# A change to a kernel

A Trainium2 kernel in Tile for eight cores. Each change is traced through the code before it is run; then its result is given, and at the end why.

## The inputs

From the reference program:

~~~python
kernel_name = 'mk_flamingo_gated_d2_seqx_r4_cd4c29'
~~~

The reference program's inputs, by name, type and shape, before any split over the cores:

~~~text
x: bfloat16 [1, 2048, 256]
ctx_1024: bfloat16 [1, 1601, 256]
g_xattn: bfloat16 [2]
g_ffn: bfloat16 [2]
L0_xattn_Wq: bfloat16 [256, 256]
L0_xattn_bq: bfloat16 [256]
L0_xattn_Wkv: bfloat16 [256, 512]
L0_xattn_bkv: bfloat16 [512]
L0_xattn_Wo: bfloat16 [256, 256]
L0_xattn_bo: bfloat16 [256]
L0_ffn_weight: bfloat16 [256, 256]
L0_ffn_bias: bfloat16 [256]
L1_xattn_w_q: bfloat16 [256, 1024]
L1_xattn_w_k: bfloat16 [256, 1024]
L1_xattn_w_v: bfloat16 [256, 1024]
L1_xattn_w_o: bfloat16 [1024, 256]
L1_ffn_router_w: bfloat16 [8, 256]
L1_ffn_w1: bfloat16 [8, 256, 512]
L1_ffn_w2: bfloat16 [8, 512, 256]
~~~

## The kernel

This version passes the check below. Lines that stand in the diff are not repeated here, as marked.

~~~python
import math
import ml_dtypes
import numpy as np
import concourse.bass as bass
from concourse import mybir
BF = mybir.dt.bfloat16
F32 = mybir.dt.float32
ACTF = mybir.ActivationFunctionType
ALU = mybir.AluOpType
AX = mybir.AxisListType
GROUPS = [list(range(8))]
NK = 1601
NKT = 13
NKP = 1664
LAST = NK - 12 * 128
EIGHT = ("core_a", "core_b", "hbm")
def input_shard_spec():
    return {
        "L1_xattn_w_k": (None, EIGHT),
        "L1_xattn_w_v": (None, EIGHT),
    }
def _b(a):
    return np.asarray(a, np.float32).astype(ml_dtypes.bfloat16)
def _pieces(v, n):
    out, rest = [], np.asarray(v, np.float64)
    for _ in range(n):
        p = _b(rest).astype(np.float64)
        out.append(p)
        rest = rest - p
    return out
def _tables():
    slopes = np.asarray([2.0 ** (-8.0 * (h + 1) / 16) for h in range(16)], np.float32)
    s1, s2 = _pieces(slopes, 2)
    ident = np.eye(128)
    e0 = np.zeros((128, 128))
    e0[0] = 1.0
    u = np.zeros((128, 4, 16))
    for h in range(16):
        g, r = divmod(h, 4)
# ... lines 40 to 55 stand in the diff
    l = np.arange(256)
    jl = np.arange(128)
    for c in range(8):
        ic = np.maximum(8 * l + c - 447, 0).astype(np.float64)
        q = np.zeros((128, 4, 256))
        for h in range(16):
            g, r = divmod(h, 4)
            b = 32 * r + 16
            q[b, g] = -s1[h]
            q[b + 1, g] = -s2[h]
            q[b + 2, g] = -s1[h]
            q[b + 3, g] = -s2[h]
            a = _pieces((s1[h] + s2[h]) * ic, 3)
            for k in range(3):
                q[b + 4 + k, g] = a[k]
        d = np.zeros((128, 128))
        for ll in range(16):
            v = 2.0 * np.minimum(jl - 8 * ll - c - 1, 0)
            for r in range(4):
                d[32 * r + ll] = v
                d[32 * r + 16 + ll] = v
        per[c, :, :1024] = q.reshape(128, 1024)
        per[c, :, 1024:] = d
# ... lines 79 to 90 stand in the diff
    pe, dve, act, pool, sp = nc.tensor, nc.vector, nc.scalar, nc.gpsimd, nc.sync
    static, kaug_np, per = _tables()
    c_static = nc.inline_tensor(static, name="c_static")
    c_kaug = nc.inline_tensor(kaug_np, name="c_kaug")
    c_per = nc.inline_tensor(per, name="c_per")
    x_d, ctx_d, out_d = ins["x"], ins["ctx_1024"], outs[0]
    pid = nc.scalar.partition_id()
    from contextlib import ExitStack
    with ExitStack() as es:
# ... lines 100 to 119 stand in the diff
            eng.dma_start(out=t_[:], in_=ins[name][:, :].rearrange("(k p) n -> p k n", p=128))
# ... lines 121 to 148 stand in the diff
        mhalf = T([128, 1], F32, "mhalf")
        rcs = T([128, 4, 16], F32, "rcs")
        ones = T([128, 1], BF, "ones")
        dve.memset(ones[:], 1.0)
        flag = T([1, 1], mybir.dt.int32, "flag")
        dve.memset(mhalf[:], -0.5)
        dve.memset(wkp[:].rearrange("p k h d -> p (k h d)").bitcast(F32), 0.0)
        dve.memset(wqp[:].rearrange("p k h d -> p (k h d)").bitcast(F32), 0.0)
# ... lines 157 to 184 stand in the diff
            sp.dma_start(out=bos[:, 256:512], in_=ins["L0_ffn_bias"].rearrange("(o d) -> o d", o=1))
            sp.dma_start(out=bv[:], in_=ins["L0_xattn_bkv"][256:512].rearrange("(k p) -> p k", p=128))
            sp.dma_start(out=gts[:, 0:2], in_=ins["g_xattn"][:].partition_broadcast(128))
            sp.dma_start(out=gts[:, 2:4], in_=ins["g_ffn"][:].partition_broadcast(128))
            wload(wo0, "L0_xattn_Wo", sp)
            wload(wf, "L0_ffn_weight", sp)
            sp.dma_start(out=rwb[:], in_=ins["L1_ffn_router_w"][:, :])
            wload(wq1, "L1_xattn_w_q", sp)
            wload(wo1, "L1_xattn_w_o", sp)
            sp.dma_start(out=w1[:], in_=ins["L1_ffn_w1"].rearrange("e (k p) f -> p e k f", p=128))
# ... lines 195 to 201 stand in the diff
            act.activation(tg[:], gts[:], ACTF.Tanh)
        def ctx_chunk(c):
            kts = range(4 * c, min(4 * c + 4, NKT))
            w = sum(128 if k < 12 else LAST for k in kts)
            ps = U("ctp", BF)
            for d in range(2):
# ... lines 208 to 249 stand in the diff
            dve.tensor_scalar(ve[:], mv[:, 1:2], 1e-5, None, ALU.add)
            rs = wk.tile([128, 1], F32, name=name + "rs")
            pool.tensor_tensor(rs[:], ve[:], mhalf[:], ALU.pow)
            return rs
        def layernorm(x_ap, name, dt=BF):
            st = wk.tile([128, 6], F32, name=name + "st")
            dve.bn_stats(st[:], x_ap)
            mv = wk.tile([128, 2], F32, name=name + "mv")
            dve.bn_aggr(mv[:], st[:])
            rs = rstd_of(mv, name)
            xn = wk.tile([128, 256], dt, name=name + "xn")
            dve.tensor_scalar(xn[:], x_ap, mv[:, 0:1], rs[:], ALU.subtract, ALU.mult)
            return xn
        def transposed(src, n, name):
            out = wk.tile([128, n, 128], BF, name=name)
            ps = M(name + "p", BF)
            for i in range(n):
                pe.transpose(ps[:, 128 * i : 128 * i + 128], src[:, 128 * i : 128 * i + 128], ident)
            dve.tensor_copy(out[:], ps[:, 0 : 128 * n].rearrange("p (n w) -> p n w", n=n))
            return out
        X = [T([128, 256], F32, f"x_{t}") for t in range(2)]
        qpos = T([128, 4, 256], BF, "qpos")
        qneg = T([128, 4, 256], BF, "qneg")
        def q0_proj(t):
            xn = layernorm(xb[:, t, :], "l0")
            xT = transposed(xn, 2, "xT0")
            ps = M("q0p")
            for g in range(4):
                o = ps[:, 128 * g : 128 * g + 128]
                for k in range(2):
                    pe.matmul(o, wqp[:, k, 4 * g : 4 * g + 4, :].rearrange("p h d -> p (h d)"), xT[:, k, :], start=k == 0, stop=False)
                pe.matmul(o, bias[:, B_Q + 128 * g : B_Q + 128 * g + 128], e0, start=False, stop=True)
            psv = ps[:].rearrange("p (g l) -> p g l", g=4)
            sl = slice(128 * t, 128 * t + 128)
            for gs in (slice(0, 1), slice(1, 4)):
                dve.scalar_tensor_tensor(qpos[:, gs, sl], psv[:, gs], 0.25, qaug[:, gs, sl], ALU.mult, ALU.add)
                dve.scalar_tensor_tensor(qneg[:, gs, sl], psv[:, gs], 0.25, qaug[:, gs, sl], ALU.mult, ALU.subtract)
        def score0(h, kt, t, dst):
            g, r = divmod(h, 4)
            rows = slice(32 * r, 32 * r + 32)
            l0, l1 = 128 * t, 128 * t + 128
            x0, x1 = 16 * kt + 56, 16 * kt + 72
            cx0, cx1 = max(x0, l0), min(x1, l1)
            ops = []
            lhs = k0[rows, g, 128 * kt : 128 * kt + 128]
            re = min(max(x1, l0), l1)
            if re > l0:
                ops.append((lhs, qpos[rows, g, l0:re], l0, re))
            if re < l1:
                ops.append((lhs, qneg[rows, g, re:l1], re, l1))
            if cx1 > cx0:
                ops.append((dtab[rows, :], utab[rows, g, cx0 - x0 : cx1 - x0], cx0, cx1))
            for i, (a, b, s, e) in enumerate(ops):
                pe.matmul(
                    dst[:, s - l0 : e - l0], a, b, start=i == 0, stop=i == len(ops) - 1,
                    skip_group_check=len(ops) > 1,
                )
        def score1(h, kt, t, dst):
# ... lines 308 to 328 stand in the diff
                            stop=kt == NKT - 1,
# ... lines 330 to 357 stand in the diff
            dve.tensor_scalar(ok[:], r, 1e18, None, ALU.is_le)
            dve.scalar_tensor_tensor(ok[:], r, 1e-24, ok[:], ALU.is_ge, ALU.mult)
            okm = wk.tile([128, 1], BF, name="okm")
            dve.tensor_reduce(okm[:], ok[:], AX.X, ALU.min)
            ps = M("okp")
            pe.matmul(ps[0:1, 0:1], okm[:], ones[:], start=True, stop=True)
            dve.tensor_scalar(flag[:], ps[0:1, 0:1], 127.5, None, ALU.is_lt)
        def safe_attention(layer, t, O):
# ... lines 366 to 372 stand in the diff
                        g, r = divmod(h, 4)
                        rows = slice(32 * r, 32 * r + 32)
                        qs = [qpos[rows, g, 128 * t : 128 * t + 128], qneg[rows, g, 128 * t : 128 * t + 128]]
                        kk = k0[rows, g, :]
                    else:
                        rows = slice(64 * b, 64 * b + 64)
                        qs, kk = [q1T[t][rows, p, :]], k1[rows, p, :]
                    for n, q in enumerate(qs):
                        ps = U("un")
                        for i in range(2):
                            c0, c1 = lo + 512 * i, min(lo + 512 * i + 512, hi)
                            pe.matmul(ps[:, i, 0 : c1 - c0], q, kk[:, c0:c1], start=True, stop=True)
                        flat = ps[:].rearrange("p b w -> p (b w)")[:, 0 : hi - lo]
                        if n == 0:
                            dve.tensor_copy(S[:, lo:hi], flat)
                        else:
                            dve.tensor_tensor(S[:, lo:hi], flat, S[:, lo:hi], ALU.min)
                nm = wk.tile([128, 1], F32, name="nm")
                dve.tensor_reduce(nm[:], S[:, 0:NK], AX.X, ALU.max, negate=True)
                acc = M("acc")
                for i, (lo, hi) in enumerate(((0, 1024), (1024, NK))):
                    P = pp.tile([128, 2, 512], BF, name="pt", tag="pt")
                    Pf = P[:].rearrange("p b w -> p (b w)")
                    act.activation(Pf[:, 0 : hi - lo], S[:, lo:hi], ACTF.Exp, bias=nm[:, 0:1])
                    ps = U("un", BF)
                    PT = pp.tile([128, 2, 512], BF, name="pt", tag="pt")
                    kts = range(8 * i, min(8 * i + 8, NKT))
                    for kt in kts:
                        n = 128 if kt < 12 else LAST
                        c = 128 * (kt - 8 * i)
                        pe.transpose(ps[0:n, 0, c : c + 128], Pf[:, c : c + n], ident)
                    PTf = PT[:].rearrange("p b w -> p (b w)")
                    full = 1024 if i == 0 else 512
                    dve.tensor_copy(PTf[:, 0:full], ps[:, 0, 0:full])
                    if i == 1:
                        dve.tensor_copy(PTf[0:LAST, 512:640], ps[0:LAST, 0, 512:640])
                    for kt in kts:
                        n = 128 if kt < 12 else LAST
                        c = 128 * (kt - 8 * i)
                        v = v0[0:n, kt, h, :] if layer == 0 else v1[0:n, p, kt, b, :]
                        pe.matmul(acc[:, 0:dd], PTf[0:n, c : c + 128], v, start=kt == 0, stop=kt == NKT - 1)
                rc = wk.tile([128, 1], F32, name="src")
# ... lines 415 to 425 stand in the diff
                ffn0(t)
# ... lines 427 to 432 stand in the diff
                    ph = M("upa")
                    up(e, xT, ph)
# ... lines 435 to 446 stand in the diff
            for k in range(2):
                pe.matmul(ps[:, 0:256], oT[:, k, :], wo0[:, k, :], start=k == 0, stop=False)
            pe.matmul(ps[:, 0:256], e0, bias[:, B_O : B_O + 256], start=False, stop=True)
            dve.scalar_tensor_tensor(X[t][:], ps[:, 0:256], tg[:, 0:1], xb[:, t, :], ALU.mult, ALU.add)
        def mx(src, n, name):
            f = 256 * n
            nb = 8 * n
            am = wk.tile([128, nb], F32, name=name + "am")
            s3 = src.rearrange("p (b k) -> p b k", k=32)
            dve.tensor_reduce(am[:], s3, AX.X, ALU.max, apply_absolute_value=True)
            sc = wk.tile([128, nb], F32, name=name + "sc")
            dve.tensor_scalar(sc[:], am[:], 1.0 / 7.5, 1e-30, ALU.mult, ALU.max)
            iv = wk.tile([128, nb], F32, name=name + "iv")
            dve.reciprocal(iv[:], sc[:])
            v = wk.tile([128, f], F32, name=name + "v")
            v3 = v[:].rearrange("p (b k) -> p b k", k=32)
            dve.tensor_tensor(v3, s3, iv[:].unsqueeze(2).to_broadcast([128, nb, 32]), ALU.mult)
            m2 = wk.tile([128, f], F32, name=name + "m2")
            I32 = mybir.dt.int32
            dve.tensor_scalar(m2[:].bitcast(I32), v[:].bitcast(I32), 0x7F800000, None, ALU.bitwise_and)
            dve.tensor_scalar(m2[:], m2[:], 1.0, 1.5 * 2.0**20, ALU.max, ALU.mult)
            dve.scalar_tensor_tensor(v[:], v[:], -(2.0**-20), m2[:], ALU.add, ALU.add)
            dve.tensor_tensor(v[:], v[:], m2[:], ALU.subtract)
            o = wk.tile([128, f], BF, name=name + "o")
            dve.tensor_tensor(
                o[:].rearrange("p (b k) -> p b k", k=32), v3, sc[:].unsqueeze(2).to_broadcast([128, nb, 32]), ALU.mult
            )
            return o
        wdT = T([128, 2, 256], BF, "wdT")
        def ffn_weight():
            ps = M("wdp", BF)
            for o in range(2):
                wd = mx(wf[:, o, :], 1, "mx")
                for i in range(2):
                    pe.transpose(
                        ps[:, 256 * i + 128 * o : 256 * i + 128 * o + 128],
                        wd[:, 128 * i : 128 * i + 128],
                        ident,
                    )
            dve.tensor_copy(wdT[:], ps[:, 0:512].rearrange("p (i o) -> p i o", i=2))
        def ffn0(t):
            xn = layernorm(X[t][:], "l1", F32)
            xd = mx(xn[:], 1, "mx")
            xT = transposed(xd, 2, "xT1")
            ps = M("f0p")
            for k in range(2):
                pe.matmul(ps[:, 0:256], xT[:, k, :], wdT[:, k, :], start=k == 0, stop=False)
            pe.matmul(ps[:, 0:256], e0, bias[:, B_F : B_F + 256], start=False, stop=True)
            dve.scalar_tensor_tensor(X[t][:], ps[:, 0:256], tg[:, 2:3], X[t][:], ALU.mult, ALU.add)
        q1T = [T([128, 8, 128], BF, f"q1T{t}") for t in range(2)]
        def q1_proj(t):
            xn = layernorm(X[t][:], "l2")
            xT = transposed(xn, 2, "xT2")
            for half in range(2):
                ps = M("q1p")
                for i in range(4):
                    p = 4 * half + i
                    for k in range(2):
                        pe.matmul(
                            ps[:, 128 * i : 128 * i + 128], wq1[:, k, 128 * p : 128 * p + 128], xT[:, k, :],
                            start=k == 0, stop=k == 1,
                        )
                dve.tensor_scalar(
                    q1T[t][:, 4 * half : 4 * half + 4, :], ps[:].rearrange("p (i l) -> p i l", i=4), 0.125, None, ALU.mult
                )
        def out_proj1(t, O):
            oT = transposed(O[:].rearrange("p h d -> p (h d)"), 8, "oT1")
            ps = M("o1p")
            for k in range(8):
                pe.matmul(ps[:, 0:256], oT[:, k, :], wo1[:, k, :], start=k == 0, stop=k == 7)
            dve.scalar_tensor_tensor(X[t][:], ps[:, 0:256], tg[:, 1:2], X[t][:], ALU.mult, ALU.add)
        rwT = T([128, 2, 8], BF, "rwT")
        def router_weight():
            ps = M("rwp", BF)
            for k in range(2):
                pe.transpose(ps[:, 16 * k : 16 * k + 8], rwb[:, 128 * k : 128 * k + 128], ident[0:8, 0:8])
            dve.tensor_copy(rwT[:], ps[:, 0:32].rearrange("p (k e) -> p k e", k=2)[:, :, 0:8])
        y = [T([128, 256], BF, f"y_{t}") for t in range(2)]
        hpre = cp.tile([128, 8, 512], BF, name="hpre", tag="k0h")
        def route(t):
            xn = layernorm(X[t][:], "l3")
            xT = transposed(xn, 2, "xT3")
            ps = M("lgp")
            for k in range(2):
                pe.matmul(ps[:, 0:8], xT[:, k, :], rwT[:, k, :], start=k == 0, stop=k == 1)
            lg = wk.tile([128, 8], F32, name="lg")
            dve.tensor_copy(lg[:], ps[:, 0:8])
            return xT, lg
        def gates(lg):
            mx8 = wk.tile([128, 8], F32, name="mx8")
            ix8 = wk.tile([128, 8], mybir.dt.uint32, name="ix8")
            dve.max_with_indices(mx8[:], ix8[:], lg[:])
            ixf = wk.tile([128, 2], F32, name="ixf")
            dve.tensor_copy(ixf[:], ix8[:, 0:2])
            df = wk.tile([128, 1], F32, name="df")
            dve.tensor_tensor(df[:], mx8[:, 0:1], mx8[:, 1:2], ALU.subtract)
            th = wk.tile([128, 1], F32, name="th")
            act.activation(th[:], df[:], ACTF.Tanh, scale=0.5)
            ww = wk.tile([128, 2], F32, name="ww")
            dve.tensor_scalar(ww[:, 0:1], th[:], 0.5, 0.5, ALU.mult, ALU.add)
            dve.tensor_scalar(ww[:, 1:2], th[:], -0.5, 0.5, ALU.mult, ALU.add)
            dve.tensor_scalar(ww[:], ww[:], tg[:, 3:4], None, ALU.mult)
            wa = wk.tile([128, 8], F32, name="wa")
            dve.tensor_scalar(wa[:], iota8, ixf[:, 0:1], ww[:, 0:1], ALU.is_equal, ALU.mult)
            we = wk.tile([128, 8], F32, name="we")
            dve.tensor_scalar(we[:], iota8, ixf[:, 1:2], ww[:, 1:2], ALU.is_equal, ALU.mult)
            dve.tensor_tensor(we[:], we[:], wa[:], ALU.add)
            return we
        def up(e, xT, dst):
            for f in range(4):
                for k in range(2):
                    pe.matmul(
                        dst[:, 128 * f : 128 * f + 128], w1[:, e, k, 128 * f : 128 * f + 128], xT[:, k, :],
                        start=k == 0, stop=k == 1,
                    )
        def down(t, e, hT, we):
            pw = M("w2p")
            for f in range(4):
                pe.matmul(pw[:, 0:256], hT[:, e % 2, 128 * f : 128 * f + 128], w2[:, e, f, :], start=f == 0, stop=f == 3)
            dst = X[t][:] if e < 7 else y[t][:]
            dve.scalar_tensor_tensor(dst, pw[:, 0:256], we[:, e : e + 1], X[t][:], ALU.mult, ALU.add)
        k1 = T([128, 8, NKP], BF, "k1")
# ... lines 569 to 597 stand in the diff
                i0 = cc.remote_dma_broadcast_einops(k1[:], k1m[:], remote_sem=cc.sems[0], repeat="R p f -> S p R f")
                v1f = v1[:].rearrange("p r k b d -> p r (k b d)")
                i1 = cc.remote_dma_broadcast_einops(
                    v1f, v1m[:].rearrange("p k b d -> p (k b d)"), remote_sem=cc.sems[1], repeat="R p f -> S p R f"
# ... lines 602 to 639 stand in the diff
            def gates_a():
                st["we"] = gates(st["lg"])
            def up_a(e):
# ... lines 643 to 652 stand in the diff
                act.activation(hT[:], hpre[:, 2 * j : 2 * j + 2, :], ACTF.Gelu)
                ha.append(hT)
            out_proj1(1, O1[1])
            xT, lg = route(1)
            guard_flag()
            for e in range(8):
                down(0, e, ha[e // 2], st["we"])
            for j in range(4):
                ph = U("upb")
                for e in (2 * j, 2 * j + 1):
                    up(e, xT, ph[:, e % 2, :])
                if j == 0:
                    we = gates(lg)
                hT = pp.tile([128, 2, 512], BF, name="pt", tag="pt")
                act.activation(hT[:], ph[:], ACTF.Gelu)
                hb.append(hT)
                for e in (2 * j, 2 * j + 1):
                    down(1, e, hT, we)
            bad = nc.values_load(flag[:], min_val=0, max_val=1)
            with tc.If(bad > 0, preferred_fallthrough_block=False):
                safe_path()
            yy = cp.tile([128, 2, 8, 256], BF, name="yall", tag="ctxy")
            yall = [yy[:, t] for t in range(2)]
            with tc.collective(replica_groups=GROUPS, shared_outs=yall, sems=2) as cc:
                for t in range(2):
                    inc = cc.remote_dma_broadcast_einops(yall[t], y[t][:], remote_sem=cc.sems[t], repeat="R p f -> S p R f")
                    cc.wait_inc(cc.sems[t], inc, acquire=[yall[t]])
            for t in range(2):
                sp.dma_start(
                    out=out_d[0, 1024 * t : 1024 * t + 1024, :].rearrange("(p r) d -> p r d", r=8), in_=yall[t]
                )
~~~

## The check

Each version is built for the chip and then run in the instruction-level simulator with its race detector on. The run must end, and the outputs must be finite and agree with the reference within bounds. A version can fail by a data race, a semaphore race, a deadlock, NaN or inf, wrong values, a read of memory that it has not written, or a refusal by the build. The simulator fills memory that was never written with NaN and refuses most reads of bytes that still belong to an earlier tile. Tile gives a tile its slot at its first write; tiles of one tag take their slots in the order in which the code first writes them, while other ready work may be reordered; a deadlock over slots is found when the kernel is built. The race detector takes semaphore waits and drains, with what follows from them, as order. Queue order serves between TensorE's matmuls and transposes, except in the row-tile case below; on another engine it does not order a compute instruction's write after an earlier compute instruction's read, whatever the distance. It also counts as data races, when nothing orders them, two engines on one PSUM bank and 32-partition quadrant, reads included; two matmuls from different row tiles of one tiling mode into one bank and quadrant; and two Pool instructions in which different Q7 cores both read or both write the same 16 partitions, the cores being counted from each operand's start partition. A wait on an engine's compute instruction covers its earlier compute instructions. Most reads of SBUF or PSUM bytes last written under another tensor's name are refused, padding included.

## Change 1, to the kernel above

~~~diff
--- before.py
+++ after.py
@@ -40,16 +40,15 @@
         for ll in range(16):
             u[32 * r + ll, g, ll] = s1[h]
             u[32 * r + 16 + ll, g, ll] = s2[h]
-    kaug = np.zeros((128, NKP))
+    kaug = np.zeros((7, NKP + 128))
     j = np.arange(NK)
     hi, lo = (j // 128) * 128, j % 128
+    kaug[0, :NK] = kaug[1, :NK] = hi
+    kaug[2, :NK] = kaug[3, :NK] = lo
+    kaug[4:7, :NK] = 1.0
     for r in range(4):
-        b = 32 * r + 16
-        kaug[b, :NK] = hi
-        kaug[b + 1, :NK] = hi
-        kaug[b + 2, :NK] = lo
-        kaug[b + 3, :NK] = lo
-        kaug[b + 4 : b + 7, :NK] = 1.0
+        for i in range(7):
+            kaug[i, NKP + 32 * r + 16 + i] = 1.0
     iota8 = np.tile(np.arange(8.0), (128, 1))
     static = np.concatenate([ident, e0, u.reshape(128, 64), iota8], axis=1)
     per = np.zeros((8, 128, 1024 + 128))
@@ -79,12 +78,10 @@
     return _b(static), _b(kaug), _b(per)
 S_ID, S_E0, S_U, S_IO = 0, 128, 256, 320
 S_W = 328
-def _units(layer, t):
-    if layer == 0 and t == 0:
-        cuts = [list(range(a, min(a + 4, NKT))) for a in range(0, NKT, 4)]
-        return [[(p, kt) for kt in c] for p in range(8) for c in cuts]
-    pairs = [0, 2, 4, 6, 1, 3, 5, 7] if layer == 0 else range(8)
-    blocks = [(p, kt) for p in pairs for kt in range(NKT)]
+def _units():
+    order = [(0, 0), (1, 0), (0, 1), (0, 2), (0, 3), (1, 1), (1, 2), (1, 3)]
+    blocks = [(0, t, 2 * g + b, kt) for t, g in order for b in range(2) for kt in range(NKT)]
+    blocks += [(1, t, p, kt) for t in range(2) for p in range(8) for kt in range(NKT)]
     return [blocks[u : u + 4] for u in range(0, len(blocks), 4)]
 def kernel(tc, ins, outs):
     nc = tc.nc
@@ -100,20 +97,31 @@
         cp = es.enter_context(tc.sbuf_pool(name="const", bufs=1))
         wk = es.enter_context(tc.sbuf_pool(name="work", bufs=2))
         pp = es.enter_context(tc.sbuf_pool(name="probs", bufs=4))
-        ups = es.enter_context(tc.psum_pool(name="units", bufs=3))
-        mps = es.enter_context(tc.psum_pool(name="misc", bufs=2))
+        ups = es.enter_context(tc.psum_pool(name="units", bufs=2))
+        xps = es.enter_context(tc.psum_pool(name="extra", bufs=1))
+        mps = es.enter_context(tc.psum_pool(name="misc", bufs=1))
+        acp = es.enter_context(tc.psum_pool(name="accs", bufs=1))
         def T(shape, dt, name, pool_=cp, **kw):
             return pool_.tile(shape, dt, name=name, **kw)
         def M(name, dt=F32):
             return mps.tile([128, 512 if dt == F32 else 1024], dt, name=name, tag="m")
+        st_ = {"u": 0, "three": True, "bg": 0, "pair": 0}
         def U(name, dt=F32):
-            return ups.tile([128, 2, 512 if dt == F32 else 1024], dt, name=name, tag="u")
+            n = st_["u"]
+            st_["u"] += 1
+            shape = [128, 2, 512 if dt == F32 else 1024]
+            if st_["three"] and n % 3 == 2:
+                return xps.tile(shape, dt, name=name, tag="x")
+            return ups.tile(shape, dt, name=name, tag="u")
+        def BG():
+            st_["bg"] += 1
+            return bgt[:, st_["bg"] % 2, :]
         cst = T([128, S_W], BF, "cst")
         ctx = cp.tile([128, NKT, 256], BF, name="ctx", tag="ctxy")
         xb = T([128, 2, 256], BF, "xb")
         xv = x_d[0].rearrange("(t p c) d -> p t c d", p=128, c=8)
         cper = T([128, 1152], BF, "cper")
-        kaug = T([128, NKP], BF, "kaug")
+        kaug = T([7, NKP + 128], BF, "kaug")
         def wtile(name, ko, n):
             return T([128, ko, n], BF, "w_" + name)
         def wload(t_, name, eng):
@@ -121,28 +129,27 @@
             return t_
         wkv = wtile("kv", 2, 512)
         wq = wtile("q", 2, 256)
+        bqs = T([1, 256], BF, "bqs")
+        gts = T([128, 4], BF, "gts")
+        dve.memset(gts[:], 0.0)
+        tg0 = T([128, 4], F32, "tg0")
         sp.dma_start(out=ctx[:, 0:4, :], in_=ctx_d[0, 0:512, :].rearrange("(k p) d -> p k d", p=128))
         act.dma_start(out=xb[:, 0, :], in_=xv[:, 0, bass.ds(pid, 1), :].rearrange("p o d -> p (o d)"))
         sp.dma_start(out=cst[:], in_=c_static[:, :])
+        wload(wq, "L0_xattn_Wq", sp)
+        act.dma_start(out=cper[:], in_=c_per[bass.ds(pid, 1), :, :].rearrange("o p f -> p (o f)"))
         wload(wkv, "L0_xattn_Wkv", sp)
-        wload(wq, "L0_xattn_Wq", act)
-        bqs = T([1, 256], BF, "bqs")
-        act.dma_start(out=bqs[:], in_=ins["L0_xattn_bq"].rearrange("(o d) -> o d", o=1))
+        act.activation(tg0[:], gts[:], ACTF.Exp)
+        sp.dma_start(out=bqs[:], in_=ins["L0_xattn_bq"].rearrange("(o d) -> o d", o=1))
+        sp.dma_start(out=kaug[:], in_=c_kaug[:, :])
         sp.dma_start(out=ctx[:, 4:12, :], in_=ctx_d[0, 512:1536, :].rearrange("(k p) d -> p k d", p=128))
         sp.dma_start(out=ctx[0:LAST, 12, :], in_=ctx_d[0, 1536:NK, :])
-        act.dma_start(out=cper[:], in_=c_per[bass.ds(pid, 1), :, :].rearrange("o p f -> p (o f)"))
-        sp.dma_start(out=kaug[:], in_=c_kaug[:, :])
         ident = cst[:, S_ID : S_ID + 128]
         e0 = cst[:, S_E0 : S_E0 + 128]
         utab = cst[:, S_U : S_U + 64].rearrange("p (g l) -> p g l", g=4)
         iota8 = cst[:, S_IO : S_IO + 8]
         qaug = cper[:, 0:1024].rearrange("p (g l) -> p g l", g=4)
         dtab = cper[:, 1024:1152]
-        gts = T([128, 4], BF, "gts")
-        dve.memset(gts[:], 0.0)
-        tg0 = T([128, 4], F32, "tg0")
-        act.activation(tg0[:], gts[:], ACTF.Exp)
-        act.dma_start(out=xb[:, 1, :], in_=xv[:, 1, bass.ds(pid, 1), :].rearrange("p o d -> p (o d)"))
         wqp = T([128, 2, 16, 32], BF, "wqp")
         wkp = T([128, 2, 16, 32], BF, "wkp")
         bias = T([128, 1024], BF, "bias")
@@ -157,28 +164,30 @@
         dve.memset(bias[:].bitcast(F32), 0.0)
         B_Q, B_O, B_F = 0, 512, 768
         bos = T([1, 512], BF, "bos")
-        for k in range(2):
-            pool.tensor_copy(wkp[:, k, :, 0:16], wkv[:, k, 0:256].rearrange("p (h d) -> p h d", h=16))
-        for k in range(2):
-            dve.tensor_copy(wqp[:, k, :, 0:16], wq[:, k, :].rearrange("p (h d) -> p h d", h=16))
-        dve.tensor_copy(
-            bias[0:1, B_Q : B_Q + 512].rearrange("p (h d) -> p h d", h=16)[:, :, 0:16],
-            bqs[:].rearrange("p (h d) -> p h d", h=16),
-        )
         ctxT = T([128, 2, NKP], BF, "ctxT")
         pool.memset(ctxT[:, :, NK:NKP], 0.0)
         k0 = cp.tile([128, 4, NKP], BF, name="k0", tag="k0h")
         v0 = T([128, NKT, 16, 17], BF, "v0")
         pool.memset(v0[:, :, :, 16:17], 1.0)
+        def pad_weights():
+            for k in range(2):
+                pool.tensor_copy(wkp[:, k, :, 0:16], wkv[:, k, 0:256].rearrange("p (h d) -> p h d", h=16))
+            for k in range(2):
+                act.copy(wqp[:, k, :, 0:16], wq[:, k, :].rearrange("p (h d) -> p h d", h=16))
+            pool.tensor_copy(
+                bias[0:1, B_Q : B_Q + 512].rearrange("p (h d) -> p h d", h=16)[:, :, 0:16],
+                bqs[:].rearrange("p (h d) -> p h d", h=16),
+            )
         wkl, wvl = wtile("k1", 2, 128), wtile("v1", 2, 128)
         wo0, wf = wtile("o0", 2, 256), wtile("f", 2, 256)
         wq1, wo1 = wtile("q1", 2, 1024), wtile("o1", 8, 256)
         bv = T([128, 2], BF, "bv")
         rwb = T([8, 256], BF, "rwb")
-        w1 = T([128, 8, 2, 512], BF, "w1")
+        w1 = cp.tile([128, 8, 2, 512], BF, name="w1", tag="w1")
         w2 = T([128, 8, 4, 256], BF, "w2")
         tg = T([128, 4], F32, "tg")
         def late_loads():
+            act.dma_start(out=xb[:, 1, :], in_=xv[:, 1, bass.ds(pid, 1), :].rearrange("p o d -> p (o d)"))
             wload(wkl, "L1_xattn_w_k", sp)
             wload(wvl, "L1_xattn_w_v", sp)
             sp.dma_start(out=bos[:, 0:256], in_=ins["L0_xattn_bo"].rearrange("(o d) -> o d", o=1))
@@ -195,7 +204,7 @@
             sp.dma_start(out=w2[:], in_=ins["L1_ffn_w2"].rearrange("e (k p) f -> p e k f", p=128))
         def bias0():
             pool.tensor_copy(bias[0:1, B_F : B_F + 256], bos[:, 256:512])
-            psb = M("b0p")
+            psb = BG()
             for k in range(2):
                 pe.matmul(psb[0:1, 0:256], bv[:, k : k + 1], wo0[:, k, :], start=k == 0, stop=k == 1)
             dve.tensor_tensor(bias[0:1, B_O : B_O + 256], psb[0:1, 0:256], bos[:, 0:256], ALU.add)
@@ -208,42 +217,36 @@
                 for i, k in enumerate(kts):
                     n = 128 if k < 12 else LAST
                     pe.transpose(ps[:, 0, d * 512 + i * 128 : d * 512 + i * 128 + n], ctx[0:n, k, d * 128 : d * 128 + 128], ident[0:n, 0:n])
-            act.copy(
-                ctxT[:, :, c * 512 : c * 512 + w],
-                ps[:, 0, :].rearrange("p (d w) -> p d w", d=2)[:, :, 0:w],
-            )
-        def k0_chunk(g, c0, c1):
-            ps = U("k0p")
-            for i, c in enumerate(range(c0, c1)):
-                w = min(512, NKP - 512 * c)
-                for k in range(2):
-                    pe.matmul(
-                        ps[:, i, 0:w],
-                        wkp[:, k, 4 * g : 4 * g + 4, :].rearrange("p h d -> p (h d)"),
-                        ctxT[:, k, 512 * c : 512 * c + w],
-                        start=k == 0,
-                        stop=k == 1,
-                    )
-            lo, hi = 512 * c0, min(512 * c1, NKP)
-            dve.tensor_tensor(
-                k0[:, g, lo:hi], ps[:].rearrange("p b w -> p (b w)")[:, 0 : hi - lo], kaug[:, lo:hi], ALU.add
-            )
+            src = ps[:, 0, :].rearrange("p (d w) -> p d w", d=2)[:, :, 0:w]
+            if c == 0:
+                dve.tensor_copy(ctxT[:, 0:1, 0:w], src[:, 0:1])
+                act.copy(ctxT[:, 1:2, 0:w], src[:, 1:2])
+            else:
+                act.copy(ctxT[:, :, c * 512 : c * 512 + w], src)
+        def k0_chunk(g, c):
+            ps = BG()
+            w = min(512, NKP - 512 * c)
+            cols = slice(512 * c, 512 * c + w)
+            for k in range(2):
+                pe.matmul(
+                    ps[:, 0:w], wkp[:, k, 4 * g : 4 * g + 4, :].rearrange("p h d -> p (h d)"), ctxT[:, k, cols],
+                    start=k == 0, stop=False,
+                )
+            pe.matmul(ps[:, 0:w], kaug[:, NKP : NKP + 128], kaug[:, cols], start=False, stop=True)
+            dve.tensor_copy(k0[:, g, cols], ps[:, 0:w])
         def v0_chunk(i):
-            kts = range(4 * i, min(4 * i + 4, NKT))
-            ps = U("v0p")
+            kts = range(2 * i, min(2 * i + 2, NKT))
+            ps = BG()
             for n, kt in enumerate(kts):
                 for k in range(2):
                     pe.matmul(
-                        ps[:, n // 2, 256 * (n % 2) : 256 * (n % 2) + 256],
-                        ctxT[:, k, 128 * kt : 128 * kt + 128],
-                        wkv[:, k, 256:512],
-                        start=k == 0,
-                        stop=k == 1,
+                        ps[:, 256 * n : 256 * n + 256], ctxT[:, k, 128 * kt : 128 * kt + 128], wkv[:, k, 256:512],
+                        start=k == 0, stop=k == 1,
                     )
             n = len(kts)
             dve.tensor_copy(
-                v0[:, 4 * i : 4 * i + n, :, 0:16],
-                ps[:].rearrange("p b w -> p (b w)")[:, 0 : 256 * n].rearrange("p (n h d) -> p n h d", n=n, h=16),
+                v0[:, 2 * i : 2 * i + n, :, 0:16],
+                ps[:, 0 : 256 * n].rearrange("p (n h d) -> p n h d", n=n, h=16),
             )
         def rstd_of(mv, name):
             ve = wk.tile([128, 1], F32, name=name + "ve")
@@ -308,21 +311,23 @@
             p, r = divmod(h, 2)
             rows = slice(64 * r, 64 * r + 64)
             pe.matmul(dst, k1[rows, p, 128 * kt : 128 * kt + 128], q1T[t][rows, p, :], start=True, stop=True)
-        def attention(layer, t, O, before=None):
-            dd = 17 if layer == 0 else 65
-            dh = dd - 1
-            score = score0 if layer == 0 else score1
+        def attend(tasks):
             accs = {}
             def pv(unit, pt):
-                for s, (p, kt) in enumerate(unit):
+                for s, (layer, t, p, kt) in enumerate(unit):
+                    dd = 17 if layer == 0 else 65
+                    dh = dd - 1
+                    if kt == 0:
+                        n = st_["pair"]
+                        st_["pair"] += 1
+                        o = 34 * (n % 8) if layer == 0 else 130 * (n % 3)
+                        accs[0] = acct[:, o : o + 2 * dd]
                     for b in range(2):
                         h = 2 * p + b
-                        if p not in accs:
-                            accs[p] = M("acc")
                         rows = 128 if kt < 12 else LAST
                         v = v0[0:rows, kt, h, :] if layer == 0 else v1[0:rows, p, kt, b, :]
                         pe.matmul(
-                            accs[p][:, dd * b : dd * b + dd],
+                            accs[0][:, dd * b : dd * b + dd],
                             pt[0:rows, b, 128 * s : 128 * s + 128],
                             v,
                             start=kt == 0 and b == 0,
@@ -330,28 +335,35 @@
                             skip_group_check=True,
                         )
                     if kt == NKT - 1:
-                        av = accs.pop(p)[:, 0 : 2 * dd].rearrange("p (b d) -> p b d", b=2)
+                        av = accs[0].rearrange("p (b d) -> p b d", b=2)
                         rc = rcs[:, 2 * layer + t, 2 * p : 2 * p + 2].unsqueeze(2)
                         dve.reciprocal(rc, av[:, :, dh:dd])
                         dve.tensor_tensor(
-                            O[:, 2 * p : 2 * p + 2, :], av[:, :, 0:dh], rc.to_broadcast([128, 2, dh]), ALU.mult
+                            OO[layer][t][:, 2 * p : 2 * p + 2, :], av[:, :, 0:dh], rc.to_broadcast([128, 2, dh]), ALU.mult
                         )
+            queue = []
             prev = None
-            for i, unit in enumerate(_units(layer, t)):
-                if before is not None:
-                    before(i)
+            units = _units()
+            for i, unit in enumerate(units):
+                for f in tasks.get(("pre", i), []):
+                    f()
+                if i == THREE:
+                    st_["three"], st_["u"] = True, 0
                 ps = U("un")
-                for s, (p, kt) in enumerate(unit):
+                for s, (layer, t, p, kt) in enumerate(unit):
                     for b in range(2):
-                        score(2 * p + b, kt, t, ps[:, b, 128 * s : 128 * s + 128])
+                        (score1 if layer else score0)(2 * p + b, kt, t, ps[:, b, 128 * s : 128 * s + 128])
                 n = 128 * len(unit)
                 pt = pp.tile([128, 2, 512], BF, name="pt", tag="pt")
                 act.activation(pt[:, :, 0:n], ps[:, :, 0:n], ACTF.Exp)
                 if prev is not None:
                     pv(*prev)
                 prev = (unit, pt)
-                yield i
+                queue += tasks.get(i, [])
+                if queue:
+                    queue.pop(0)()
             pv(*prev)
+            assert not queue
         def guard_flag():
             ok = wk.tile([128, 64], F32, name="ok")
             r = rcs[:].rearrange("p a h -> p (a h)")
@@ -366,7 +378,7 @@
             dd = 17 if layer == 0 else 65
             dh = dd - 1
             for h in range(16):
-                S = cp.tile([128, NKP], F32, name="S", tag="ctxy")
+                S = cp.tile([128, NKP], F32, name="S", tag="w1")
                 p, b = divmod(h, 2)
                 for lo, hi in ((0, 1024), (1024, NK)):
                     if layer == 0:
@@ -415,11 +427,13 @@
                 dve.reciprocal(rc[:], acc[:, dh:dd])
                 dve.tensor_scalar(O[:, h, :], acc[:, 0:dh], rc[:, 0:1], None, ALU.mult)
         def safe_path():
-            nonlocal k0
+            nonlocal k0, w1, bgt
+            bgt = xps.tile([128, 2, 512], F32, name="bgt", tag="x")
             k0 = cp.tile([128, 4, NKP], BF, name="k0", tag="k0h")
             for g in range(4):
-                k0_chunk(g, 0, 2)
-                k0_chunk(g, 2, 4)
+                for c in range(4):
+                    k0_chunk(g, c)
+            st_["three"] = False
             for t in range(2):
                 safe_attention(0, t, O0[t])
                 out_proj0(t, O0[t])
@@ -427,6 +441,9 @@
                 q1_proj(t)
                 safe_attention(1, t, O1[t])
                 out_proj1(t, O1[t])
+            w1 = cp.tile([128, 8, 2, 512], BF, name="w1", tag="w1")
+            sp.dma_start(out=w1[:], in_=ins["L1_ffn_w1"].rearrange("e (k p) f -> p e k f", p=128))
+            for t in range(2):
                 xT, lg = route(t)
                 we = gates(lg)
                 for e in range(8):
@@ -435,12 +452,6 @@
                     hT = pp.tile([128, 2, 512], BF, name="pt", tag="pt")
                     act.activation(hT[:, e % 2, :], ph[:], ACTF.Gelu)
                     down(t, e, hT, we)
-        def drive(att, tasks):
-            for i in att:
-                if tasks:
-                    tasks.pop(0)()
-            while tasks:
-                tasks.pop(0)()
         def out_proj0(t, O):
             oT = transposed(O[:].rearrange("p h d -> p (h d)"), 2, "oT0")
             ps = M("o0p")
@@ -569,29 +580,27 @@
         v1 = T([128, 8, NKT, 2, 65], BF, "v1")
         k1m = T([128, NKP], BF, "k1m")
         v1m = T([128, NKT, 2, 65], BF, "v1m")
-        def k1_part(i):
-            if i == 0:
+        def k1_part(c):
+            if c == 0:
                 pool.memset(v1m[:, :, :, 64:65], 1.0)
-            ps = U("k1p")
-            lo, hi = 1024 * i, min(1024 * i + 1024, NKP)
-            for n in range(2):
-                a, b = lo + 512 * n, min(lo + 512 * n + 512, hi)
-                for k in range(2):
-                    pe.matmul(ps[:, n, 0 : b - a], wkl[:, k, :], ctxT[:, k, a:b], start=k == 0, stop=k == 1)
-            dve.tensor_copy(k1m[:, lo:hi], ps[:].rearrange("p b w -> p (b w)")[:, 0 : hi - lo])
+            ps = BG()
+            a, b = 512 * c, min(512 * c + 512, NKP)
+            for k in range(2):
+                pe.matmul(ps[:, 0 : b - a], wkl[:, k, :], ctxT[:, k, a:b], start=k == 0, stop=k == 1)
+            dve.tensor_copy(k1m[:, a:b], ps[:, 0 : b - a])
         def v1_part(i):
-            kts = range(8 * i, min(8 * i + 8, NKT))
-            ps = U("v1p")
+            kts = range(4 * i, min(4 * i + 4, NKT))
+            ps = BG()
             for n, kt in enumerate(kts):
                 for k in range(2):
                     pe.matmul(
-                        ps[:, n // 4, 128 * (n % 4) : 128 * (n % 4) + 128], ctxT[:, k, 128 * kt : 128 * kt + 128],
-                        wvl[:, k, :], start=k == 0, stop=k == 1,
+                        ps[:, 128 * n : 128 * n + 128], ctxT[:, k, 128 * kt : 128 * kt + 128], wvl[:, k, :],
+                        start=k == 0, stop=k == 1,
                     )
             n = len(kts)
             dve.tensor_copy(
-                v1m[:, 8 * i : 8 * i + n, :, 0:64],
-                ps[:].rearrange("p b w -> p (b w)")[:, 0 : 128 * n].rearrange("p (i b d) -> p i b d", b=2, d=64),
+                v1m[:, 4 * i : 4 * i + n, :, 0:64],
+                ps[:, 0 : 128 * n].rearrange("p (i b d) -> p i b d", b=2, d=64),
             )
         def exchange():
             with tc.collective(replica_groups=GROUPS, shared_outs=[k1[:], v1[:]], sems=2) as cc:
@@ -602,38 +611,20 @@
                 )
                 cc.wait_inc(cc.sems[0], i0, acquire=[k1[:]])
                 cc.wait_inc(cc.sems[1], i1, acquire=[v1[:]])
+        THREE = 40
+        acct = acp.tile([128, 512], F32, name="acct")
         O0 = [T([128, 16, 16], BF, f"O0{t}") for t in range(2)]
         O1 = [T([128, 16, 64], BF, f"O1{t}") for t in range(2)]
+        OO = [O0, O1]
         with tc.manual_schedule(engines={mybir.EngineType.Activation}):
             ctx_chunk(0)
+            pad_weights()
             q0_proj(0)
             for c in range(1, 4):
                 ctx_chunk(c)
-            def before(i):
-                if i == 0:
-                    k0_chunk(0, 0, 1)
-                    k0_chunk(0, 1, 2)
-                    v0_chunk(0)
-                if i == 1:
-                    k0_chunk(0, 2, 4)
-                    v0_chunk(1)
-                if i == 2:
-                    v0_chunk(2)
-                    v0_chunk(3)
-                if i in (4, 10, 16):
-                    k0_chunk(i // 6 + 1, 0, 2)
-                if i in (6, 12, 18):
-                    k0_chunk(i // 6, 2, 4)
+            bgt = xps.tile([128, 2, 512], F32, name="bgt", tag="x")
+            st_["three"] = False
             late_loads()
-            nop = lambda: None
-            drive(
-                attention(0, 0, O0[0], before),
-                [nop] * 7
-                + [lambda: q0_proj(1), lambda: k1_part(0), bias0, lambda: k1_part(1), lambda: v1_part(0), lambda: v1_part(1), exchange]
-                + [ffn_weight, router_weight],
-            )
-            drive(attention(0, 1, O0[1]), [lambda: out_proj0(0, O0[0]), nop, lambda: ffn0(0), nop, nop, lambda: q1_proj(0)])
-            drive(attention(1, 0, O1[0]), [lambda: out_proj0(1, O0[1]), nop, lambda: ffn0(1), nop, nop, lambda: q1_proj(1)])
             st = {}
             def pre_a():
                 st["xT"], st["lg"] = route(0)
@@ -643,10 +634,24 @@
                 ph = M("upa")
                 up(e, st["xT"], ph)
                 dve.tensor_copy(hpre[:, e, :], ph[:])
-            drive(
-                attention(1, 1, O1[1]),
-                [lambda: out_proj1(0, O1[0]), nop, pre_a, nop, gates_a] + [(lambda e=e: up_a(e)) for e in range(8)],
-            )
+            K = lambda g, c: (lambda: k0_chunk(g, c))
+            V = lambda i: (lambda: v0_chunk(i))
+            two = lambda f, g: (lambda: (f(), g()))
+            nop = lambda: None
+            tasks = {
+                ("pre", 0): [K(0, 0), K(0, 1), V(0)],
+                ("pre", 1): [V(1), K(0, 2), K(0, 3)],
+                ("pre", 2): [V(2), V(3)],
+                ("pre", 3): [V(4), V(5), V(6)],
+                4: [lambda: q0_proj(1), K(1, 0), K(1, 1), K(1, 2), K(1, 3)]
+                + [two(lambda i=i: k1_part(i), lambda i=i: v1_part(i)) for i in range(4)]
+                + [exchange, two(K(2, 0), K(2, 1)), two(K(2, 2), K(2, 3)), bias0, K(3, 0), K(3, 1), K(3, 2), K(3, 3)]
+                + [router_weight, ffn_weight],
+                33: [lambda: out_proj0(0, O0[0]), nop, lambda: ffn0(0), nop, nop, lambda: q1_proj(0)],
+                52: [lambda: out_proj0(1, O0[1]), nop, lambda: ffn0(1), nop, nop, lambda: q1_proj(1)],
+                78: [lambda: out_proj1(0, O1[0]), nop, pre_a, nop, gates_a] + [(lambda e=e: up_a(e)) for e in range(8)],
+            }
+            attend(tasks)
             ha, hb = [], []
             for j in range(4):
                 hT = pp.tile([128, 2, 512], BF, name="pt", tag="pt")
~~~

### Trace

1. The diff, hunk by hunk.
- Constants: `kaug` becomes [7, NKP+128], with a one-hot 7×128 block at column NKP.
- `_units()` becomes one flat list of (layer, t, p, kt), cut every 4 blocks.
- Pools: units 2 bufs, extra 1, misc 1, accs 1. `U` may draw tag "x"; `BG` alternates the halves of `bgt`.
- Loads are reordered; weight padding moves to `pad_weights`; `w1` gets tag "w1".
- `bias0`, `k0_chunk`, `v0_chunk`, `k1_part` and `v1_part` write `bgt` banks; `ctx_chunk(0)` splits its copy over two engines.
- `attend` replaces `attention`: one accumulator bank `acct`, sliced by pair number.
- Safe path: `S` in tag "w1", a new `bgt`, and `w1` reloaded.
- Driver: a task table keyed by unit.

2. PSUM space. "units" is 2 bufs × 2 banks = 4, "extra" 2, "misc" 1 and "accs" 1: 8 banks in all. U in BF is [128, 2, 1024] × 2 B = 4096 B, also two banks. It fits exactly. In SBUF `kaug` grows 256 B per partition and `w1` takes no new slot.

3. `kaug` arithmetic. Does `pe.matmul(ps[:, 0:w], kaug[:, NKP : NKP + 128], kaug[:, cols], ...)` give the old addend? K = 7 and both operands start at partition 0. Column 32r+16+i of the one-hot block selects row i, so partition 32r+16+i receives hi, hi, lo, lo, 1, 1, 1. The multiples of 128 up to 1536 and lo < 128 are exact in bf16. Columns past NK are zero. The DMA writes all seven rows before the read. Equal to the old table.

4. Slots of tag "x". `ctx_chunk(0..3)` draws n = 0, 1, 2, 3; n = 2 takes "x" and is evacuated by `act.copy`. `bgt` follows, first written by K(0,0). Does `bgt` end before `U` asks for "x" again? At unit 40 `st_["u"]` becomes 0, so unit 42 takes it. The list under key 4 has 5+4+1+2+1+4+2 = 19 entries, popped at units 4 to 22; the last BG user is K(3,3) at unit 20. `bgt` is finished by then.

5. Task timing against data. Layer 0 has 8 × 26 = 208 blocks = 52 units. Query tile 1 is first needed at block 26 (unit 6); `q0_proj(1)` runs at 4. Group 1 is needed at block 52 (unit 13); K(1,*) runs at 5 to 8. Group 2 is needed at block 78 (unit 19), written at 14 and 15. Group 3 is needed at block 104 (unit 26), written at 17 to 20. The last t = 0 block is 129, in unit 32, whose `pv` runs in trip 33 just before `out_proj0(0)`. Trips 52 and 78 have the same form, and the queue empties at 90 of 104 units, so `assert not queue` holds.

6. `acct`. Can `start=kt == 0 and b == 0` damage another pair? It clears the bits of the bank, not its data. Only one pair accumulates at a time, b = 1 then overwrites on clear bits, and Tile orders the DVE reads of the earlier pair against PE writes to that bank. The last layer 1 offset is 260 + 130 = 390 ≤ 512. This is sound.

7. `ctx_chunk(0)`: DVE and ACT both read bank 0 of one tile. Tile serializes two engines on the same bank of one tensor, so no collision follows.

8. Row tiles of the scores. `score0` uses `rows = slice(32 * r, 32 * r + 32)` with r = (2p+b) mod 4, and the output is `ps[:, b, 128 * s : 128 * s + 128]`, so b picks the bank. Even p gives r = b; odd p gives r = 2 + b. May one unit hold both parities? The removed code had `pairs = [0, 2, 4, 6, 1, 3, 5, 7]` for t = 1 and cut t = 0 per pair. With 8 pairs × 13 = 104 blocks, the parity changed at block 52, which is 13 × 4, a unit boundary. No old unit mixed parities.

9. The new list by hand. `for b in range(2) for kt in range(NKT)` with p = 2g+b gives p = 0 in blocks 0 to 12 and p = 1 in 13 to 25. Units 0 to 2 hold p = 0 only. Unit 3 holds blocks 12 to 15: (p 0, kt 12), (p 1, kt 0), (p 1, kt 1), (p 1, kt 2). In bank 0, slot 0 is head 0, rows 0:32, columns 0:128. Slot 1 is head 2, rows 64:96, columns 128:256. Both have K = 32 and write all 128 partitions, hence all four quadrants of one bank. Bank 1 likewise gets rows 32:64 and 96:128.

10. Does anything order the two? Between them the code issues only slot 0's b = 1 matmuls, on PE. Their operands `k0`, `qpos`, `qneg`, `dtab` and `utab` come from other engines or DMA, and slot 1 needs no result computed from slot 0. The only ACT read of `ps` comes after all four slots. The Trainium skill's PSUM page says different row tiles may not access the same bank at once and that software must synchronise them; its measurements show an error or silently wrong sums. Tile gives two TensorE instructions queue order only, which does not suffice across row tiles of one tiling mode. The suspicion stands: unit 3 contains an unordered conflict, and unit 6 (p 1, then p 0 of t = 1) repeats it.

11. Remaining places. Layer 1 uses rows 64b with bank b, so its pair crossings keep one row tile per bank. The K = 7 matmul shares a bank with K = 128 ones, a different tiling mode. With misc at one buffer, every M tile is evacuated before the next M is written, so no slot cycle shows. In the safe path, `S` and then the new `w1` follow one another in tag "w1", and `up` sees the new binding.

12. Forecast. Build, space and values show no earlier fault. The mixed-parity units arise on every run and are met at unit 3, early in layer 0; the race detector should report two row tiles in one PSUM bank and quadrant.

Verdict before the run: it fails with a data race (chance of passing: 5 in 100).

### Result

The version failed with a data race.

~~~text
concourse.bass_interp.WorkerRaceCondition: Worker process crashed during simulation: 1 (exit code 1), 2 (exit code 1), 3 (exit code 1), 4 (exit code 1), 5 (exit code 1), 6 (exit code 1), 7 (exit code 1), 8 (exit code 1)
Worker 1 raised bass_rust.PsumBankConflict: PSUM bank conflict (core 0): PE WRITE(un_394) and the earlier PE WRITE(un_394) both use PSUM bank 0, partitions 0-31, and nothing orders them: the earlier instruction is PE instruction #262 and engine PE is only synchronized with PE instructions through #232. PSUM collision: two Tensor Engine matmuls from different row tiles (stationary operands at SBUF partitions 0 and 64, tiling mode 32x128) write the same PSUM bank quadrant (partitions 0-127 and 0-127) without ordering. The PE array runs different row tiles of one tiling mode concurrently; on trn2 [cut]
Prior Instruction I-395 :  PE Matmult wait:S[Activation_88]>=9 out=[dt.float32@un_394_set:[[1024, 128], [1, 128]]] in=[dt.bfloat16@qpos_170_set:[[1024, 32], [1, 128]], dt.bfloat16@k0_154_set+1536:[[6656, 32], [1, 128]]] start_tensor_calc=True stop_tensor_calc=True tile_size=(32, 128) tile_position=(0, 0) ldweights=False  layer=timed_kernel
Current Instruction I-397 :  PE Matmult out=[dt.float32@un_394_set+128:[[1024, 128], [1, 72]]] in=[dt.bfloat16@qpos_170_set+65536:[[1024, 32], [1, 72]], dt.bfloat16@k0_154_set+425984:[[6656, 32], [1, 128]]] start_tensor_calc=True stop_tensor_calc=False tile_size=(32, 128) tile_position=(64, 0) ldweights=False  layer=timed_kernel
Prior Instruction Traceback:
File "kernel.py", line 654, in kernel
attend(tasks)
File "kernel.py", line 355, in attend
(score1 if layer else score0)(2 * p + b, kt, t, ps[:, b, 128 * s : 128 * s + 128])
File "kernel.py", line 306, in score0
pe.matmul(
Current Instruction Trac
~~~

## Trying a fix

Step 9 found this fault. The message's un_394 is unit 3: prior I-395 reads `k0` at +1536 (kt 12, head 0, position (0, 0)); current I-397 starts at partition 64 (head 2, kt 0) and writes columns from 128. A repair must change parity only at multiples of 52 blocks, because `acct` wants pairs contiguous, and keep operands ready.

~~~diff
--- before.py
+++ after.py
@@ -80,6 +80,7 @@
 S_W = 328
 def _units():
-    order = [(0, 0), (1, 0), (0, 1), (0, 2), (0, 3), (1, 1), (1, 2), (1, 3)]
-    blocks = [(0, t, 2 * g + b, kt) for t, g in order for b in range(2) for kt in range(NKT)]
+    order = [(0, 0, 0), (1, 0, 0), (0, 1, 0), (1, 1, 0)] + [(0, g, 1) for g in range(4)]
+    order += [(0, 2, 0), (0, 3, 0), (1, 2, 0), (1, 3, 0)] + [(1, g, 1) for g in range(4)]
+    blocks = [(0, t, 2 * g + b, kt) for t, g, b in order for kt in range(NKT)]
     blocks += [(1, t, p, kt) for t in range(2) for p in range(8) for kt in range(NKT)]
     return [blocks[u : u + 4] for u in range(0, len(blocks), 4)]
@@ -644,5 +645,6 @@
                 ("pre", 2): [V(2), V(3)],
                 ("pre", 3): [V(4), V(5), V(6)],
-                4: [lambda: q0_proj(1), K(1, 0), K(1, 1), K(1, 2), K(1, 3)]
+                2: [lambda: q0_proj(1)],
+                4: [K(1, 0), K(1, 1), K(1, 2), K(1, 3)]
                 + [two(lambda i=i: k1_part(i), lambda i=i: v1_part(i)) for i in range(4)]
                 + [exchange, two(K(2, 0), K(2, 1)), two(K(2, 2), K(2, 3)), bias0, K(3, 0), K(3, 1), K(3, 2), K(3, 3)]
~~~

In layer 0 parity now changes only at blocks 52, 104 and 156, all unit boundaries, so each bank of a layer 0 unit sees one row tile. Query tile 1 is first needed in unit 3 and is written in trip 2; group 1 is needed from unit 6, its chunks come in trips 4 to 7; group 3 is needed from unit 22, written by trip 19. The last t = 0 block stays 129. The remaining risk is a fault that the race hid, in the new pools, the exchange or the safe path. Chance of passing: 80 in 100.

The patched version passed the check.

The run confirms that the named race is gone, in the simulator; the patched version was not run on a chip. The patch cures the fault by regrouping, with no added wait. It gives up pair 1 directly after pair 0 and brings group 1's first use from unit 13 to unit 6. "must change parity only at multiples of 52 blocks" is too strict: any unit boundary serves, for instance with a run's last unit cut short.

## Why change 1 failed

The rule that decides the case stands in the message and on the Trainium skill's PSUM page: between matmuls from different row tiles of one tiling mode into one bank and quadrant, queue order does not serve. The first kernel had the same `score0`, but its layer 0 `_units` kept one parity per unit, so each bank of a unit met one row tile. A chip would be harmed (not run): the skill measured error 1004 at 4 or more fp32 columns.

The trace in hindsight. The forecast was right, and steps 8 to 10 decided it. Recounts of the failing version hold: 208 blocks, 52 units, 19 entries popped at 4 to 22, lists at 33, 52 and 78, the queue empty at 90 of 104, 390 columns at most.

One sentence is false as written, in step 8: "No old unit mixed parities". Old layer 1 used `range(8)` in cuts of 4, so its unit 3 held pairs 0 and 1; it was harmless because `score1` takes rows 64r with r = b. The claim holds for layer 0.

The patched version's pass settles, for the simulator, the bank mixing K = 7 with K = 128 and the single misc slot. No second fault was named.

To carry over. When a change reorders or regroups blocks that share a PSUM bank, work out each matmul's stationary start partition for every group that crosses a boundary: row tiles of one tiling mode must not meet in one bank and quadrant on queue order alone.
